# A change to a kernel

A Trainium2 kernel in raw Bass for eight cores. Each change is traced through the code before it is run; then its result is given, and at the end why.

## The inputs

From the reference program:

~~~python
kernel_name = 'mk_seq_preln_d1_jaxref_1024_80472a'
def setup_inputs(seed: int = 0):
    np.random.seed(seed)
    _w = jnp.asarray
    def _L0_attn_setup():
        import jax, jax.numpy as jnp
        import numpy as np
        B, S, D, H, DH, FF = (4, 4096, 1024, 16, 64, 4096)
        EPS = 1e-06
        def _layer_norm(x, g, b):
            m = jnp.mean(x, axis=-1, keepdims=True)
            v = jnp.mean(jnp.square(x - m), axis=-1, keepdims=True)
            return (x - m) * jax.lax.rsqrt(v + 1e-05) * g + b
        key = jax.random.key(seed)
        ks = jax.random.split(key, 8)
        s = 0.02
        return {'src': jax.random.normal(ks[0], (B, S, D), dtype=jnp.float32), 'Wq': jax.random.normal(ks[1], (D, H * DH), dtype=jnp.float32) * s, 'bq': jnp.zeros((H * DH,), jnp.float32), 'Wk': jax.random.normal(ks[2], (D, H * DH), dtype=jnp.float32) * s, 'bk': jnp.zeros((H * DH,), jnp.float32), 'Wv': jax.random.normal(ks[3], (D, H * DH), dtype=jnp.float32) * s, 'bv': jnp.zeros((H * DH,), jnp.float32), 'Wo': jax.random.normal(ks[4], (H * DH, D), dtype=jnp.float32) * s, 'bo': jnp.zeros((D,), jnp.float32), 'W1': jax.random.normal(ks[5], (D, FF), dtype=jnp.float32) * s, 'b1': jnp.zeros((FF,), jnp.float32), 'W2': jax.random.normal(ks[6], (FF, D), dtype=jnp.float32) * s, 'b2': jnp.zeros((D,), jnp.float32), 'g1': jnp.ones((D,), jnp.float32), 'be1': jnp.zeros((D,), jnp.float32), 'g2': jnp.ones((D,), jnp.float32), 'be2': jnp.zeros((D,), jnp.float32)}
    _L0_attn_in = _L0_attn_setup()
    def _L0_ffn_setup():
        import jax, jax.numpy as jnp
        import numpy as np
        R = 64
        key = jax.random.key(seed)
        k1, k2, k3 = jax.random.split(key, 3)
        B, S, D_IN, D_OUT = (8, 4096, 1024, 1024)
        x = jax.random.normal(k1, (B, S, D_IN), dtype=jnp.float32)
        weight = jax.random.normal(k2, (D_OUT, D_IN), dtype=jnp.float32) * (1.0 / np.sqrt(D_IN))
        disha = jax.random.normal(k3, (R, D_OUT), dtype=jnp.float32) * 0.01
        return {'x': x, 'weight': weight, 'disha': disha}
    _L0_ffn_in = _L0_ffn_setup()
    _d = {
        "L0_attn_src": _L0_attn_in["src"],
        "L0_attn_Wq": _L0_attn_in["Wq"],
        "L0_attn_bq": _L0_attn_in["bq"],
        "L0_attn_Wk": _L0_attn_in["Wk"],
        "L0_attn_bk": _L0_attn_in["bk"],
        "L0_attn_Wv": _L0_attn_in["Wv"],
        "L0_attn_bv": _L0_attn_in["bv"],
        "L0_attn_Wo": _L0_attn_in["Wo"],
        "L0_attn_bo": _L0_attn_in["bo"],
        "L0_attn_W1": _L0_attn_in["W1"],
        "L0_attn_b1": _L0_attn_in["b1"],
        "L0_attn_W2": _L0_attn_in["W2"],
        "L0_attn_b2": _L0_attn_in["b2"],
        "L0_attn_g1": _L0_attn_in["g1"],
        "L0_attn_be1": _L0_attn_in["be1"],
        "L0_attn_g2": _L0_attn_in["g2"],
        "L0_attn_be2": _L0_attn_in["be2"],
        "L0_ffn_weight": _L0_ffn_in["weight"],
        "L0_ffn_disha": _L0_ffn_in["disha"],
    }
    _x0 = _d["L0_attn_src"]
    _d["L0_attn_src"] = jax.random.normal(jax.random.fold_in(jax.random.key(seed), 1), (8, 4096, 1024), dtype=_x0.dtype)
    del _x0
    return _d
~~~

## The kernel

This version passes the check below. Parts that the changes do not touch are left out, as marked.

~~~python
import contextlib
import numpy as np
import ml_dtypes
import concourse.bass as bass
import concourse.mybir as mybir
from concourse.bass_utils import run_bass_kernel_spmd
F32 = mybir.dt.float32
BF16 = mybir.dt.bfloat16
U8 = mybir.dt.uint8
AF = mybir.ActivationFunctionType
ALU = mybir.AluOpType
S, D, P, T, H, DH, FF = 4096, 1024, 128, 32, 16, 64, 4096
NCH = D // P
NFCH = FF // P
NSUP = T // 2
NG = T // 4
HALF = 512
EPS_LN = 1e-5
EPS_Z = 1e-6
BF = np.dtype(ml_dtypes.bfloat16)
def build_nc():
    nc = bass.Bass("TRN2", target_bir_lowering=False, dynamic_dma_scratch_size=2048)
    x_d = nc.dram_tensor("x", [S, D], F32, kind="ExternalInput").ap()
    wq_d = nc.dram_tensor("Wq", [D, D], F32, kind="ExternalInput").ap()
    wk_d = nc.dram_tensor("Wk", [D, D], F32, kind="ExternalInput").ap()
    wv_d = nc.dram_tensor("Wv", [D, D], F32, kind="ExternalInput").ap()
    wo_d = nc.dram_tensor("Wo", [D, D], F32, kind="ExternalInput").ap()
    w1_d = nc.dram_tensor("W1", [D, FF], F32, kind="ExternalInput").ap()
    w2_d = nc.dram_tensor("W2", [FF, D], F32, kind="ExternalInput").ap()
    wf_d = nc.dram_tensor("WfT", [D, D], F32, kind="ExternalInput").ap()
    dsh_d = nc.dram_tensor("disha2", [P, D], F32, kind="ExternalInput").ap()
    bqc_d = nc.dram_tensor("bqc", [P, NCH], F32, kind="ExternalInput").ap()
    bvc_d = nc.dram_tensor("bvc", [P, NCH], F32, kind="ExternalInput").ap()
    b1_d = nc.dram_tensor("b1c", [P, NFCH], F32, kind="ExternalInput").ap()
    bkb_d = nc.dram_tensor("bkr", [P, D], F32, kind="ExternalInput").ap()
    bob_d = nc.dram_tensor("bor", [P, D], F32, kind="ExternalInput").ap()
    b2b_d = nc.dram_tensor("b2r", [P, D], F32, kind="ExternalInput").ap()
    g1_d = nc.dram_tensor("g1r", [P, D], F32, kind="ExternalInput").ap()
    be1_d = nc.dram_tensor("be1r", [P, D], F32, kind="ExternalInput").ap()
    g2_d = nc.dram_tensor("g2r", [P, D], F32, kind="ExternalInput").ap()
    be2_d = nc.dram_tensor("be2r", [P, D], F32, kind="ExternalInput").ap()
    idb_d = nc.dram_tensor("identb", [P, P], BF16, kind="ExternalInput").ap()
    one_d = nc.dram_tensor("onesb", [P, P], BF16, kind="ExternalInput").ap()
    out_d = nc.dram_tensor("out", [S, D], F32, kind="ExternalOutput").ap()
    qt_d = nc.dram_tensor("qt_s", [NSUP, P, 2 * D], BF16, kind="Internal").ap()
    xb_d = nc.dram_tensor("xb_s", [T, P, D], F32, kind="Internal").ap()
    ARENA = 227072
    es = contextlib.ExitStack()
    with es:
        arena = es.enter_context(nc.sbuf_tensor("arena", [P, ARENA], U8))
        av = arena.ap()
        def VF(off, n):
            return av[:, off:off + 4 * n].bitcast(F32)
        def VB(off, n):
            return av[:, off:off + 2 * n].bitcast(BF16)
        def chunks(v):
            return v.rearrange("p (c s) -> p c s", c=NCH)
        w2_v = [VB(2048 * c, D) for c in range(NFCH)]
        REG = [65536 + 16384 * r for r in range(6)]
# ... lines 60 to 66 left out
        W = 163840
        srcT = [chunks(VB(REG[3], NCH * 512)), chunks(VB(REG[3] + 8192, NCH * 512)),
                chunks(VB(W + 53248, NCH * 512))]
        xbuf = [VF(W, D), VF(W + 4096, D)]
        zf = VF(W + 8192, D)
        kacc = VF(W + 12288, D)
        xbst = VF(W + 16384, D)
        be2b = VF(W + 20480, D)
        kbf = [VB(W + 24576, D), VB(W + 26624, D)]
        vbf = [VB(W + 28672, D), VB(W + 30720, D)]
        srcbf = [VB(W + 32768, D), VB(W + 34816, D)]
        kahi, kalo = srcbf
        qst = VB(W + 36864, 4 * D).rearrange("p (u c s) -> p u c s", u=4, c=NCH)
        bk1b = VF(W + 45056, D)
        eq = [VB(W + 49152, 512), VB(W + 50176, 512)]
        ebf = VB(W + 51200, D)
        slot = [VF(W + 4096 * k, D) for k in range(6)]
        g1b, be1b = VF(W + 24576, D), VF(W + 28672, D)
        bob = VB(W + 32768, D)
        nb = VB(W + 34816, D)
        g2b = VF(W + 36864, D)
        dsh2 = g2b
        x1T = [chunks(VB(W + 45056, NCH * 256)), chunks(VB(W + 40960, NCH * 256))]
        hT = [VB(W + 49152 + 512 * k, 256) for k in range(3)]
        qs = VB(W + 51200, 2 * D).rearrange("p (u c s) -> p u c s", u=2, c=NCH)
        qs1 = VB(W + 20480, 2 * D).rearrange("p (u c s) -> p u c s", u=2, c=NCH)
# ... lines 93 to 102 left out
        bqc, bq1c = VF(o + 1024, NCH), VF(o + 1056, NCH)
# ... lines 104 to 115 left out
        psY = es.enter_context(nc.psum_tensor("psY", [P, 2048], F32))
        psH = es.enter_context(nc.psum_tensor("psH", [P, 1024], F32))
        psS = es.enter_context(nc.psum_tensor("psS", [P, 1024], F32))
# ... lines 119 to 122 left out
        sbf = [psS.ap().bitcast(BF16)[:, 1024 * k:1024 * (k + 1)] for k in range(2)]
        psT = sbf[1]
        ps_ks = sbank[1][:, 0:NCH]
        def sema(name):
            return es.enter_context(nc.semaphore(name))
        s_id, s_const, s_rows = sema("id_in"), sema("const_in"), sema("rows_in")
        s_wk, s_wv, s_wq, s_wo = sema("wk_in"), sema("wv_in"), sema("wq_in"), sema("wo_in")
        s_w2, s_w1 = sema("w2_in"), [sema("w1_in%d" % j) for j in range(4)]
        s_x = [sema("x_in0"), sema("x_in1")]
        s_xbst = sema("xb_out")
        s_qst, s_q = sema("qt_out"), sema("qt_in")
        s_q1, s_g1, s_g2, s_bo, s_b2 = (sema("qt1_in"), sema("g1_in"), sema("g2_in"),
                                        sema("bo_in"), sema("b2_in"))
        s_xs, s_xb = [sema("xs_in0"), sema("xs_in1")], sema("xb_in")
        s_wf, s_dsh = [sema("wf_in0"), sema("wf_in1")], sema("dsh_in")
        s_out = [sema("out0"), sema("out1")]
        a_mem, a_bn, a_var, a_ln, a_rstd = (sema("a_mem"), sema("a_bn"), sema("a_var"),
                                            sema("a_ln"), sema("a_rstd"))
        a_src, a_tr, a_ev, a_k, a_v, a_z = (sema("a_src"), sema("a_tr"), sema("a_ev"),
                                            sema("a_k"), sema("a_v"), sema("a_z"))
        a_ke, a_kb, a_vb, a_kv, a_ks, a_xb = (sema("a_ke"), sema("a_kb"), sema("a_vb"),
                                              sema("a_kv"), sema("a_ks"), sema("a_xb"))
        a_q, a_qe, a_qm, a_qt = sema("a_q"), sema("a_qe"), sema("a_qm"), sema("a_qt")
        f_hi, f_lo, f_ks, f_kc, f_kv, f_kvz, f_ksz = (
            sema("f_hi"), sema("f_lo"), sema("f_ks"), sema("f_kc"), sema("f_kv"), sema("f_kvz"),
            sema("f_ksz"))
        f_nm, f_m, f_me, f_md, f_den, f_ln, f_z, f_q, f_mem = (
            sema("f_nm"), sema("f_m"), sema("f_me"), sema("f_md"), sema("f_den"), sema("f_ln"),
            sema("f_z"), sema("f_q"), sema("f_mem"))
        b_h, b_g, b_y, b_yd = sema("b_h"), sema("b_g"), sema("b_y"), sema("b_yd")
# ... lines 153 to 164 left out
        def home(j, sub):
            return slot[2 * (j % 3) + sub]
        def side(j):
            return slot[2 * ((j + 2) % 3) + 1]
        def ring(j, k):
            return slot[2 * (j % 3) + 1][:, HALF * (k % 2):HALF * (k % 2 + 1)]
        def qbuf(j):
            return qs1 if j == 1 else qs
        q_last = [sbank[0], ybank[2], sbank[0], ybank[3]]
        def q_bank(n):
            return sbank[0] if n < NCH * (NG - 2) else q_last[n % 4]
        def sync_a(sy):
# ... lines 177 to 191 left out
        def pool_a(gp):
            def x_be2(t):
                gp.wait_ge(s_x[t % 2], 16 * (t // 2 + 1))
                if t >= 1:
                    gp.wait_ge(s_xbst, 16 * t)
                else:
                    gp.wait_ge(s_rows, 64)
                gp.tensor_tensor(xbst[:, :], xbuf[t % 2][:, :], be2b[:, :], ALU.add).then_inc(a_xb, 1)
            def k_sum(t):
                gp.wait_ge(a_kb, t + 1)
                if t == 0:
                    gp.tensor_copy(kacc[:, :], kbf[0][:, :]).then_inc(a_ks, 1)
                else:
                    gp.wait_ge(a_ks, t)
                    gp.tensor_tensor(kacc[:, :], kacc[:, :], kbf[t % 2][:, :],
                                     ALU.add).then_inc(a_ks, 1)
            for w in range(NCH):
                gp.dma_start(wk_v[:, w, :], wk_d[w * P:(w + 1) * P, :]).then_inc(s_wk, 16)
# ... lines 210 to 213 left out
            x_be2(0)
            x_be2(1)
            for t in range(T):
                if t + 2 < T:
                    x_be2(t + 2)
                k_sum(t)
                gp.dma_start(w2_v[t][:, :], w2_d[t * P:(t + 1) * P, :]).then_inc(s_w2, 16)
                if t < NCH:
                    gp.dma_start(wo_v[:, t, :], wo_d[t * P:(t + 1) * P, :]).then_inc(s_wo, 16)
                elif t < 2 * NCH:
                    w = t - NCH
                    gp.dma_start(w1_v[0][:, w, :],
                                 w1_d[w * P:(w + 1) * P, 0:D]).then_inc(s_w1[0], 16)
        def q_exp(sc, n):
            c = n % NCH
            sc.wait_ge(a_q, n + 1)
            if n >= 2:
                sc.wait_ge(a_qt, n - 1)
            sc.activation(eq[n % 2][:, :], q_bank(n), AF.Exp, bias=bqc[:, c:c + 1]).then_inc(a_qe, 1)
        def q_store(eng, g):
            eng.wait_ge(a_qt, NCH * (g + 1))
            for u in range(2):
                eng.dma_start(qt_d[2 * g + u],
                              qst[:, 2 * u:2 * u + 2, :, :].rearrange("p u c s -> p (u c s)")
                              ).then_inc(s_qst, 16)
        def act_a(sc):
            def rstd(t):
                sc.wait_ge(a_var, t + 1)
                sc.activation(r0c[:, t:t + 1], r0c[:, t:t + 1], AF.Ln, bias=EPS_LN).then_inc(a_ln, 1)
                sc.wait_ge(a_ln, t + 1)
                sc.activation(r0c[:, t:t + 1], r0c[:, t:t + 1], AF.Exp,
                              scale=-0.5).then_inc(a_rstd, 1)
            def k_exp(t):
                sc.wait_ge(a_z, t + 1)
                if t >= 1:
                    sc.wait_ge(a_kb, t)
                sc.activation(ebf[:, :], zf[:, :], AF.Exp, bias=-1.0).then_inc(a_ke, 1)
            def v_out(t):
                sc.wait_ge(a_v, t + 1)
                if t >= 2:
                    sc.wait_ge(a_kv, t - 1)
                sc.activation(vbf[t % 2][:, :], psV, AF.Copy).then_inc(a_vb, 1)
            sc.wait_ge(a_mem, 3)
            for t in range(3):
                rstd(t)
            for t in range(T):
                if t + 3 < T:
                    rstd(t + 3)
                if t >= 8 and t % 4 == 0:
                    q_store(sc, t // 4 - 2)
                k_exp(t)
                if 4 <= t < T - 4:
                    q_exp(sc, 2 * (t - 4))
                v_out(t)
                if 4 <= t < T - 4:
                    q_exp(sc, 2 * (t - 4) + 1)
        def q_out(v, n):
            g, c = n // NCH, n % NCH
            v.wait_ge(a_qe, n + 1)
            v.tensor_scalar(eq[n % 2][:, :], eq[n % 2][:, :], 1.0, None, ALU.min).then_inc(a_qm, 1)
            v.wait_ge(a_qm, n + 1)
            if c == 0 and g >= 1:
                v.wait_ge(s_qst, 32 * g)
            v.scalar_tensor_tensor(qst[:, :, c, :], q_bank(n).rearrange("p (u s) -> p u s", u=4),
                                   bq1c[:, c:c + 1],
                                   eq[n % 2][:, :].rearrange("p (u s) -> p u s", u=4),
                                   ALU.add, ALU.max).then_inc(a_qt, 1)
        def dve_a(v):
            def stats(t):
                p = t % 2
                v.wait_ge(s_x[p], 16 * (t // 2 + 1))
                if t >= 2:
                    v.wait_ge(a_var, t - 1)
                v.bn_stats(bnst[p][:, 0, :], xbuf[p][:, 0:512])
                v.bn_stats(bnst[p][:, 1, :], xbuf[p][:, 512:1024]).then_inc(a_bn, 1)
                v.wait_ge(a_bn, t + 1)
                v.bn_aggr(mrc[:, :, t], bnst[p][:, :, :]).then_inc(a_var, 1)
            def norm(t):
                if t >= 2:
                    v.wait_ge(a_tr, t - 1)
                v.wait_ge(a_rstd, t + 1)
                v.tensor_scalar(srcbf[t % 2][:, :], xbuf[t % 2][:, :], m0c[:, t:t + 1],
                                r0c[:, t:t + 1], ALU.subtract, ALU.mult).then_inc(a_src, 1)
            def evac(t):
                g, lo = t // 4, (t % 4) * P
                v.wait_ge(a_tr, t + 1)
                if g >= 3:
                    v.wait_ge(a_q, NCH * (g - 2))
                v.tensor_copy(srcT[g % 3][:, :, lo:lo + P], chunks(psT)).then_inc(a_ev, 1)
            def k_in(t):
                v.wait_ge(a_k, t + 1)
                if t >= 1:
                    v.wait_ge(a_kb, t)
                else:
                    v.wait_ge(a_mem, 6)
                v.tensor_tensor(zf[:, :], psK, bk1b[:, :], ALU.add).then_inc(a_z, 1)
            def k_out(t):
                v.wait_ge(a_ke, t + 1)
                if t >= 2:
                    v.wait_ge(a_kv, t - 1)
                    v.wait_ge(a_ks, t - 1)
                v.scalar_tensor_tensor(kbf[t % 2][:, :], ebf[:, :], 1.0, zf[:, :], ALU.min,
                                       ALU.max).then_inc(a_kb, 1)
            v.memset(ec[:, 0:1], EPS_LN).then_inc(a_mem, 1)
            v.memset(km1[:, 0:1], -1.0).then_inc(a_mem, 1)
            v.memset(kez[:, 0:1], EPS_Z).then_inc(a_mem, 1)
            v.memset(mhc[:, 0:1], -0.5).then_inc(a_mem, 1)
            stats(0)
            stats(1)
            norm(0)
            norm(1)
            v.wait_ge(s_const, 32)
            v.tensor_scalar(bk1b[:, :], bk1b[:, :], 1.0, None, ALU.add).then_inc(a_mem, 1)
            v.tensor_scalar(bq1c[:, :], bqc[:, :], 1.0, None, ALU.add).then_inc(a_mem, 1)
            evac(0)
            stats(2)
            for t in range(T):
                if t + 1 < T:
                    evac(t + 1)
                if t + 2 < T:
                    norm(t + 2)
                if t + 3 < T:
                    stats(t + 3)
                k_in(t)
                k_out(t)
                if 4 <= t < T - 4:
                    q_out(v, 2 * (t - 4))
                    q_out(v, 2 * (t - 4) + 1)
        def q_proj(te, n):
            g, c = n // NCH, n % NCH
            if n < NCH * (NG - 2):
                if n >= 1:
                    te.wait_ge(a_qt, n)
            elif n % 2 == 0:
                te.wait_ge(a_qt, n - 1 if n > NCH * (NG - 2) else n)
            elif n < NCH * (NG - 2) + 4:
                te.wait_ge(a_vb, T)
            else:
                te.wait_ge(a_qt, n - 3)
            for w in range(NCH):
                ii = te.matmul(q_bank(n), wq_v[:, w, c * P:(c + 1) * P], srcT[g % 3][:, w, :],
                               start=(w == 0), stop=(w == NCH - 1))
            ii.then_inc(a_q, 1)
        def kv_sum(te, t):
            te.wait_ge(a_kb, t + 1)
            te.wait_ge(a_vb, t + 1)
            for c in range(NCH):
                ii = te.matmul(psH[:, c * P:(c + 1) * P], vbf[t % 2][:, c * P:(c + 1) * P],
                               kbf[t % 2][:, c * P:(c + 1) * P],
                               start=(t == 0 and c in (0, 4)), stop=(t == T - 1 and c in (3, 7)))
            ii.then_inc(a_kv, 1)
        def pe_a(te):
            def src_tr(t):
                te.wait_ge(a_src, t + 1)
                if t >= 1:
                    te.wait_ge(a_ev, t)
                else:
                    te.wait_ge(s_id, 16)
                for c in range(NCH):
                    ii = te.transpose(psT[:, c * P:(c + 1) * P],
                                      srcbf[t % 2][:, c * P:(c + 1) * P], identb[:, :])
                ii.then_inc(a_tr, 1)
            def proj(t, ps, wgt, done):
                lo = (t % 4) * P
                for w in range(NCH):
                    for nh in range(2):
                        ii = te.matmul(ps[:, nh * 512:(nh + 1) * 512],
                                       srcT[(t // 4) % 3][:, w, lo:lo + P],
                                       wgt[:, w, nh * 512:(nh + 1) * 512],
                                       start=(w == 0), stop=(w == NCH - 1))
                ii.then_inc(done, 1)
            src_tr(0)
            for t in range(T):
                if t + 1 < T:
                    src_tr(t + 1)
                te.wait_ge(a_ev, t + 1)
                if t == 0:
                    te.wait_ge(s_wk, 16 * NCH)
# ... lines 392 to 407 left out
        def x_in(sy, j, sub):
            sy.dma_start(home(j, sub)[:, :], x_d[(2 * j + sub) * P:(2 * j + sub + 1) * P, :]
                         ).then_inc(s_xs[sub], 16)
        def src_norm(sc, j, sub):
            t = 2 * j + sub
            sc.wait_ge(s_xs[sub], 16 * (j + 1))
            sc.activation(home(j, sub)[:, :], home(j, sub)[:, :], AF.Identity,
                          bias=nm0c[:, t:t + 1], scale=r0c[:, t:t + 1]).then_inc(b_src, 1)
        def bo_add(gp, j, sub):
            gp.wait_ge(b_src, 2 * j + sub + 1)
            gp.tensor_tensor(home(j, sub)[:, :], home(j, sub)[:, :], bob[:, :],
                             ALU.add).then_inc(b_bo, 1)
        def attn(te, j, sub, nh, bank):
            for c in range(NCH):
                ii = te.matmul(bank, qbuf(j)[:, sub, c, :],
                               m_v[:, c, nh * HALF:(nh + 1) * HALF], start=(c == 0),
                               stop=(c == NCH - 1))
            ii.then_inc(b_at, 1)
        def t_add(v, j, sub, nh, bank):
            half = home(j, sub)[:, nh * HALF:(nh + 1) * HALF]
            v.wait_ge(b_at, 4 * j + 2 * sub + nh + 1)
            v.wait_ge(b_bo, 2 * j + sub + 1)
            v.tensor_tensor(half, bank, half, ALU.add).then_inc(b_t, 1)
        def t_stats(v, j, sub):
            n = 2 * j + sub + 1
            v.wait_ge(b_t, 2 * n)
            v.bn_stats(bnst[sub][:, 0, :], home(j, sub)[:, 0:512])
            v.bn_stats(bnst[sub][:, 1, :], home(j, sub)[:, 512:1024]).then_inc(b_bnt, 1)
            v.wait_ge(b_bnt, n)
            v.bn_aggr(mvt[sub][:, :], bnst[sub][:, :, :]).then_inc(b_mvt, 1)
        def t_rstd(gp, j, sub):
            gp.wait_ge(b_mvt, 2 * j + sub + 1)
            gp.tensor_scalar(rt[sub][:, :], mvt[sub][:, 1:2], EPS_LN, None,
                             ALU.add).then_inc(b_et, 1)
            gp.wait_ge(b_et, 2 * j + sub + 1)
            gp.tensor_tensor(rt[sub][:, :], rt[sub][:, :], mhc[:, :], ALU.pow).then_inc(b_rt, 1)
        def x1(v, j, sub):
            n, hm = 2 * j + sub + 1, home(j, sub)
            v.wait_ge(b_mvt, n)
            v.scalar_tensor_tensor(hm[:, :], hm[:, :], mvt[sub][:, 0:1], g1b[:, :], ALU.subtract,
                                   ALU.mult).then_inc(b_gt, 1)
            v.wait_ge(b_gt, n)
            v.wait_ge(b_rt, n)
            v.scalar_tensor_tensor(hm[:, :], hm[:, :], rt[sub][:, 0:1], be1b[:, :], ALU.mult,
                                   ALU.add).then_inc(b_x1, 1)
        def x1_cast(sc, j, sub):
            sc.wait_ge(b_x1, 2 * j + sub + 1)
            if sub == 1:
                sc.wait_ge(b_tx, 2 * j + 1)
            elif j >= 2:
                sc.wait_ge(b_tn, 2 * (j - 1))
            elif j == 1:
                sc.wait_ge(b_tx, 2)
            sc.activation(nb[:, :], home(j, sub)[:, :], AF.Copy).then_inc(b_x1b, 1)
        def b2_add(gp, j, sub):
            gp.wait_ge(b_x1b, 2 * j + sub + 1)
            gp.tensor_tensor(home(j, sub)[:, :], home(j, sub)[:, :], b2b[:, :],
                             ALU.add).then_inc(b_b2, 1)
        def x1_tr(te, j, sub, bank):
            te.wait_ge(b_x1b, 2 * j + sub + 1)
            for c in range(NCH):
                ii = te.transpose(bank[:, c * P:(c + 1) * P], nb[:, c * P:(c + 1) * P],
                                  identb[:, :])
            ii.then_inc(b_tx, 1)
        def x1_out(sc, j, sub, bank):
            sc.wait_ge(b_tx, 2 * j + sub + 1)
            if j >= 2:
                sc.wait_ge(b_h, NFCH * (j - 1))
            elif j == 1:
                sc.wait_ge(s_qst, 32 * NG)
            sc.activation(x1T[j % 2][:, :, sub * P:(sub + 1) * P], chunks(bank),
                          AF.Copy).then_inc(b_xT, 1)
        def den(te, j, k, bank, done):
            for c in (2 * k, 2 * k + 1):
                lo = 256 * (c % 2)
                ii = te.matmul(bank[:, lo:lo + 256].rearrange("p (u s) -> p u s", u=2),
                               ksb[:, c, :], qbuf(j)[:, :, c, :], start=(c % 2 == 0),
                               stop=(c % 2 == 1))
            ii.then_inc(done, 1)
        def den_out(sc, j, k, bank):
            sc.wait_ge(b_den, 4 * (j - 2) + k + 1)
            if k >= 2:
                sc.wait_ge(b_qh, 4 * (j - 2) + k - 1)
            elif j >= 3:
                sc.wait_ge(s_out[1], 16 * (j - 2))
            sc.activation(ring(j, k), bank, AF.Identity, bias=EPS_Z).then_inc(b_de, 1)
        def q_hat(v, j, k, z, done):
            pair = qbuf(j)[:, :, 2 * k:2 * k + 2, :].rearrange("p u c s -> p c u s")
            v.tensor_tensor(pair, pair, z.rearrange("p (c u s) -> p c u s", c=2, u=2),
                            ALU.mult).then_inc(done, 1)
        def q_scale(v, j, k):
            n = 4 * (j - 2) + k + 1
            v.wait_ge(b_de, n)
            v.reciprocal(ring(j, k), ring(j, k)).then_inc(b_rc, 1)
            v.wait_ge(b_rc, n)
            q_hat(v, j, k, ring(j, k), b_qh)
        def xb_in(sy, j, sub):
            sy.dma_start(side(j)[:, :], xb_d[2 * j + sub]).then_inc(s_xb, 16)
        def u_add(v, j, k):
            half = home(j, k // 2)[:, (k % 2) * HALF:(k % 2 + 1) * HALF]
            v.wait_ge(b_yd, 4 * j + k + 1)
            v.wait_ge(b_b2, 2 * j + k // 2 + 1)
            v.tensor_tensor(half, ybank[k], half, ALU.add).then_inc(b_u, 1)
        def u_stats(v, j, sub):
            n = 2 * j + sub + 1
            v.wait_ge(b_u, 2 * n)
            v.bn_stats(bnst[2 + sub][:, 0, :], home(j, sub)[:, 0:512])
            v.bn_stats(bnst[2 + sub][:, 1, :], home(j, sub)[:, 512:1024]).then_inc(b_bnu, 1)
            v.wait_ge(b_bnu, n)
            v.bn_aggr(mvu[sub][:, :], bnst[2 + sub][:, :, :]).then_inc(b_mvu, 1)
        def u_rstd(gp, j, sub):
            gp.wait_ge(b_mvu, 2 * j + sub + 1)
            gp.tensor_scalar(ru[sub][:, :], mvu[sub][:, 1:2], EPS_LN, None,
                             ALU.add).then_inc(b_eu, 1)
            gp.wait_ge(b_eu, 2 * j + sub + 1)
            gp.tensor_tensor(ru[sub][:, :], ru[sub][:, :], mhc[:, :], ALU.pow).then_inc(b_ru, 1)
        def u_gain(v, j, sub):
            hm = home(j, sub)
            if j == 0 and sub == 0:
                v.wait_ge(s_g2, 16)
            v.wait_ge(b_mvu, 2 * j + sub + 1)
            v.scalar_tensor_tensor(hm[:, :], hm[:, :], mvu[sub][:, 0:1], g2b[:, :], ALU.subtract,
                                   ALU.mult).then_inc(b_gu, 1)
        def xa(v, j, sub):
# ... lines 532 to 535 left out
            v.scalar_tensor_tensor(hm[:, :], hm[:, :], ru[sub][:, 0:1], side(j)[:, :], ALU.mult,
                                   ALU.add).then_inc(b_xa, 1)
            v.wait_ge(b_xa, n)
            v.bn_stats(bnst[4 + sub][:, 0, :], hm[:, 0:512])
# ... lines 540 to 542 left out
        def x_rstd(gp, j, sub):
            gp.wait_ge(b_mvx, 2 * j + sub + 1)
            gp.tensor_scalar(rx[sub][:, :], mvx[sub][:, 1:2], EPS_LN, None,
                             ALU.add).then_inc(b_ex, 1)
            gp.wait_ge(b_ex, 2 * j + sub + 1)
            gp.tensor_tensor(rx[sub][:, :], rx[sub][:, :], mhc[:, :], ALU.pow).then_inc(b_rx, 1)
        def n_norm(v, j, sub):
            n = 2 * j + sub + 1
            v.wait_ge(b_rx, n)
            if sub == 0:
                v.wait_ge(b_tx, min(2 * j + 4, 2 * NSUP))
            else:
                v.wait_ge(b_tn, 2 * j + 1)
            v.tensor_scalar(nb[:, :], home(j, sub)[:, :], mvx[sub][:, 0:1], rx[sub][:, 0:1],
                            ALU.subtract, ALU.mult).then_inc(b_n, 1)
        def n_tr(te, j, sub, bank):
            te.wait_ge(b_n, 2 * j + sub + 1)
            for c in range(NCH):
                ii = te.transpose(bank[:, c * P:(c + 1) * P], nb[:, c * P:(c + 1) * P],
                                  identb[:, :])
            ii.then_inc(b_tn, 1)
        def n_out(sc, j, sub, bank):
            n = 2 * j + sub + 1
            sc.wait_ge(b_tn, n)
            if n >= 2:
                sc.wait_ge(b_wf, 2 * (n - 1))
            sc.activation(nT[:, :, :], chunks(bank), AF.Copy).then_inc(b_nT, 1)
        def final(te, j, sub, nh, bank):
            te.wait_ge(b_nT, 2 * j + sub + 1)
            for c in range(NCH):
                ii = te.matmul(bank, nT[:, c, :], wf_v[:, c, nh * HALF:(nh + 1) * HALF],
                               start=(c == 0), stop=(c == NCH - 1))
            ii.then_inc(b_wf, 1)
        def o_add(v, j, sub, nh, bank):
            half = home(j, sub)[:, nh * HALF:(nh + 1) * HALF]
            v.wait_ge(b_wf, 4 * j + 2 * sub + nh + 1)
            v.tensor_tensor(half, bank, half, ALU.add).then_inc(b_o, 1)
        def o_store(sy, j, sub):
            t = 2 * j + sub
            sy.wait_ge(b_o, 2 * t + 2)
            sy.dma_start(out_d[t * P:(t + 1) * P, :], home(j, sub)[:, :]).then_inc(s_out[sub], 16)
# ... lines 584 to 587 left out
        def sync_f(sy):
            sy.wait_ge(a_src, T)
            sy.wait_ge(a_xb, T)
            x_in(sy, 0, 0)
            x_in(sy, 0, 1)
            sy.wait_ge(a_kb, T)
            sy.wait_ge(a_q, Q0)
            sy.dma_start(qs[:, :, :, :].rearrange("p u c s -> p (u c s)"), qt_d[0]
                         ).then_inc(s_q, 16)
            sy.dma_start(qs1[:, :, :, :].rearrange("p u c s -> p (u c s)"), qt_d[1]
                         ).then_inc(s_q1, 16)
            sy.wait_ge(a_kv, T)
            sy.wait_ge(a_ks, T)
            sy.dma_start(g1b[:, :], g1_d).then_inc(s_g1, 16)
            sy.dma_start(be1b[:, :], be1_d).then_inc(s_g1, 16)
            sy.wait_ge(f_lo, 1)
            sy.wait_ge(f_kvz, 2)
            sy.wait_ge(b_src, 2)
            x_in(sy, 1, 0)
            x_in(sy, 1, 1)
            q_store(sy, NG - 2)
            q_store(sy, NG - 1)
            sy.wait_ge(s_xbst, 16 * T)
        def pool_f(gp):
            gp.wait_ge(a_mem, 6)
            gp.wait_ge(a_k, T)
            for w in range(NCH):
                gp.dma_start(w1_v[1][:, w, :],
                             w1_d[w * P:(w + 1) * P, D:2 * D]).then_inc(s_w1[1], 16)
            gp.wait_ge(a_q, Q0)
            gp.dma_start(b2b[:, :], b2b_d).then_inc(s_b2, 16)
            gp.wait_ge(f_ks, 1)
            gp.dma_start(bob[:, :], bob_d).then_inc(s_bo, 16)
            gp.wait_ge(s_bo, 16)
            bo_add(gp, 0, 0)
            bo_add(gp, 0, 1)
            gp.wait_ge(f_m, 16)
            for w in range(NCH):
                gp.dma_start(w1_v[2][:, w, :],
                             w1_d[w * P:(w + 1) * P, 2 * D:3 * D]).then_inc(s_w1[2], 16)
            t_rstd(gp, 0, 0)
            bo_add(gp, 1, 0)
            t_rstd(gp, 0, 1)
            bo_add(gp, 1, 1)
            gp.wait_ge(s_b2, 16)
            b2_add(gp, 0, 0)
            b2_add(gp, 0, 1)
            gp.wait_ge(a_q, NCH * NG)
            for w in range(NCH):
                gp.dma_start(w1_v[3][:, w, :],
                             w1_d[w * P:(w + 1) * P, 3 * D:4 * D]).then_inc(s_w1[3], 16)
        def act_f(sc):
            def m_out(j):
                c, nh = j // 2, j % 2
                sc.wait_ge(f_m, j + 1)
                sc.activation(m_v[:, c, nh * HALF:(nh + 1) * HALF], mbank[j % 4],
                              AF.Copy).then_inc(f_me, 1)
            def z_inv(j, k, bank):
                n = 4 * j + k + 1
                sc.wait_ge(f_den, n)
                if n >= 3:
                    sc.wait_ge(f_q, n - 2)
                sc.activation(zring[k % 2], bank, AF.Ln, bias=EPS_Z).then_inc(f_ln, 1)
                sc.wait_ge(f_ln, n)
                sc.activation(zring[k % 2], zring[k % 2], AF.Exp, scale=-1.0).then_inc(f_z, 1)
            q_exp(sc, Q0)
            q_exp(sc, Q0 + 1)
# ... lines 655 to 678 left out
        def dve_f(v):
            def m_out(j):
                c, nh = j // 2, j % 2
                v.wait_ge(f_m, j + 1)
                v.tensor_copy(m_v[:, c, nh * HALF:(nh + 1) * HALF], mbank[j % 4]).then_inc(f_md, 1)
            def z_mul(j, k):
                v.wait_ge(f_z, 4 * j + k + 1)
                q_hat(v, j, k, zring[k % 2], f_q)
            v.wait_ge(a_q, Q0)
            v.memset(kvz[:, :], 0.0).then_inc(f_mem, 1)
            v.memset(ksb[:, :, :], 0.0).then_inc(f_mem, 1)
# ... lines 690 to 692 left out
            v.wait_ge(a_ks, T)
            v.wait_ge(a_tr, T)
            v.tensor_copy(kahi[:, :], kacc[:, :]).then_inc(f_hi, 1)
            v.wait_ge(f_hi, 1)
# ... lines 697 to 704 left out
            for r in range(2):
# ... lines 706 to 712 left out
                v.tensor_tensor(kzp[a:b, :, a:b], kvp[a:b, :, a:b], ztmp[a:b, :, a:b],
                                ALU.add).then_inc(f_kvz, 1)
            for n in range(3, 6):
                q_out(v, Q0 + n)
# ... lines 717 to 733 left out
        def pe_f(te):
            def m_proj(j):
# ... lines 736 to 739 left out
                elif j >= 4:
                    te.wait_ge(f_me if j % 2 == 0 else f_md, (j - 4) // 2 + 1)
                te.matmul(mbank[j % 4], kvz[:, c * P:(c + 1) * P],
                          wo_v[:, c, nh * HALF:(nh + 1) * HALF], start=True,
# ... lines 744 to 749 left out
            te.wait_ge(a_z, T)
            te.wait_ge(a_ev, T)
            for nh in range(2):
                for part in (kahi, kalo):
# ... lines 754 to 764 left out
            for k in range(4):
                if k == 0:
                    te.wait_ge(s_q, 16)
                    te.wait_ge(f_kc, 1)
                    te.wait_ge(f_ksz, 2)
                else:
                    te.wait_ge(f_ln, k)
                den(te, 0, k, sbank[1], f_den)
                for j in range(4 * k, 4 * k + 4):
# ... lines 774 to 784 left out
            q_proj(te, Q0 + 12)
            te.wait_ge(s_q1, 16)
            te.wait_ge(b_t, 2)
            den(te, 1, 0, ybank[0], f_den)
            x1_tr(te, 0, 0, sbf[1])
            for k in range(1, 4):
                q_proj(te, Q0 + 12 + k)
                if k >= 2:
                    te.wait_ge(f_ln, 4 + k - 1)
                den(te, 1, k, ybank[k % 2], f_den)
            te.wait_ge(b_xT, 1)
            x1_tr(te, 0, 1, sbf[1])
        def sync_b(sy, i):
            if i == 0:
                sy.wait_ge(s_qst, 32 * NG)
                sy.dma_start(dsh2[:, :], dsh_d).then_inc(s_dsh, 16)
                sy.wait_ge(f_q, 8)
                for h in range(16):
                    c, lo = h // 2, HALF * (h % 2)
                    if h >= 2:
                        sy.wait_ge(b_ws, h - 1)
                    sy.dma_start(zring[h % 2], wf_d[c * P:(c + 1) * P, lo:lo + HALF]
                                 ).then_inc(s_wf[h % 2], 16)
                sy.wait_ge(b_ws, 16)
                sy.dma_start(g2b[:, :], g2_d).then_inc(s_g2, 16)
            else:
                sy.wait_ge(b_xa, 2 * i - 1)
                xb_in(sy, i - 1, 1)
                if i + 1 < NSUP:
                    sy.wait_ge(b_xa, 2 * i)
                    x_in(sy, i + 1, 1)
                o_store(sy, i - 1, 0)
                o_store(sy, i - 1, 1)
            if i + 2 < NSUP:
                if i >= 1:
                    sy.wait_ge(s_out[0], 16 * i)
                x_in(sy, i + 2, 0)
                sy.wait_ge(b_at, 4 * (i + 2) if i >= 1 else 4)
                sy.dma_start(qs[:, :, :, :].rearrange("p u c s -> p (u c s)"), qt_d[i + 2]
                             ).then_inc(s_q, 16)
                sy.wait_ge(b_qh, 4 * (i + 1))
            else:
                sy.wait_ge(s_out[1], 16 * i)
            xb_in(sy, i, 0)
        def pool_b(gp, i):
            def w_sum(h):
                c, lo = h // 2, HALF * (h % 2)
                gp.wait_ge(s_wf[h % 2], 16 * (h // 2 + 1))
                if h == 0:
                    gp.wait_ge(s_dsh, 16)
                gp.tensor_tensor(wf_v[:, c, lo:lo + HALF], zring[h % 2], dsh2[:, lo:lo + HALF],
                                 ALU.add).then_inc(b_ws, 1)
            if i == 0:
                t_rstd(gp, 1, 0)
# ... lines 839 to 861 left out
        def y_done(n):
            return n + 1 - (n + 1) // NFCH
        def act_b(sc, i):
            pre, post, far = i + 1 < NSUP, i >= 1, i + 2 < NSUP
            for c in range(NFCH):
                n = NFCH * i + c
                sc.wait_ge(b_h, n + 1)
                if n == 0:
                    sc.wait_ge(a_qt, NCH * NG)
                if n >= 3:
                    if c == 2:
# ... lines 873 to 875 left out
                sc.activation(hT[n % 3][:, :], hbank[n % 2], AF.Gelu,
                              bias=b1c[:, c:c + 1]).then_inc(b_g, 1)
                if c == 9 and post:
                    n_out(sc, i - 1, 0, sbf[0])
# ... lines 880 to 934 left out
                for k in range(4):
                    q_scale(v, i + 2, k)
        def y_step(te, n):
            i, c = n // NFCH, n % NFCH
            te.wait_ge(b_g, n + 1)
            if n == 0:
                te.wait_ge(s_w2, 16 * NFCH)
                te.wait_ge(f_ln, 8)
                te.wait_ge(a_qt, NCH * NG)
            for k in range(4):
                if c == 0 and i >= 1:
                    te.wait_ge(b_u, 4 * (i - 1) + k + 1)
                ii = te.matmul(ybank[k], hT[n % 3][:, (k // 2) * P:(k // 2 + 1) * P],
                               w2_v[c][:, (k % 2) * HALF:(k % 2 + 1) * HALF], start=(c == 0),
                               stop=(c == NFCH - 1))
                if c == NFCH - 1:
                    ii.then_inc(b_yd, 1)
            if c < NFCH - 1:
                ii.then_inc(b_y, 1)
        def pe_b(te, i):
            pre, post, far = i + 1 < NSUP, i >= 1, i + 2 < NSUP
            for c in range(NFCH):
# ... lines 957 to 969 left out
                if c == 0 and pre:
                    if i >= 1:
                        te.wait_ge(b_qh, 4 * i)
                        te.wait_ge(b_de, 4 * i)
                    else:
                        te.wait_ge(f_q, 8)
                        te.wait_ge(a_qt, NCH * NG)
                    attn(te, i + 1, 0, 0, sbank[0])
                if c == 1 and pre:
                    attn(te, i + 1, 0, 1, sbank[1])
                if c == 8 and post:
                    te.wait_ge(b_t, 4 * (i + 1) + 1 if pre else 4 * NSUP)
                    te.wait_ge(b_xT, 2 * i + 2)
                    n_tr(te, i - 1, 0, sbf[0])
# ... lines 984 to 1012 left out
                if c == 21 and far:
                    te.wait_ge(s_q, 16 * (i + 2))
                    te.wait_ge(b_t, 4 * (i + 1) + 4)
                    den(te, i + 2, 0, sbank[1], b_den)
# ... lines 1017 to 1030 left out
        LAST = NSUP - 1
        def sync_e(sy):
            sy.wait_ge(b_xa, 2 * LAST + 1)
            xb_in(sy, LAST, 1)
            o_store(sy, LAST, 0)
            o_store(sy, LAST, 1)
            sy.wait_ge(s_out[0], 16 * NSUP)
            sy.wait_ge(s_out[1], 16 * NSUP)
        def pool_e(gp):
            u_rstd(gp, LAST, 0)
            u_rstd(gp, LAST, 1)
            x_rstd(gp, LAST, 0)
            x_rstd(gp, LAST, 1)
        def act_e(sc):
            n_out(sc, LAST, 0, sbf[0])
            n_out(sc, LAST, 1, sbf[1])
# ... lines 1047 to 1075 left out
            def _(sy):
                sync_a(sy)
                sync_f(sy)
                for i in range(NSUP):
                    sync_b(sy, i)
                sync_e(sy)
            @blk.gpsimd
            def _(gp):
                pool_a(gp)
                pool_f(gp)
                for i in range(NSUP):
                    pool_b(gp, i)
                pool_e(gp)
            @blk.scalar
            def _(sc):
                act_a(sc)
                act_f(sc)
                for i in range(NSUP):
                    act_b(sc, i)
                act_e(sc)
            @blk.vector
            def _(v):
                dve_a(v)
                dve_f(v)
                for i in range(NSUP):
                    dve_b(v, i)
                dve_e(v)
            @blk.tensor
            def _(te):
                pe_a(te)
                pe_f(te)
                for i in range(NSUP):
                    pe_b(te, i)
                pe_e(te)
    return nc
def kernel(**inputs):
    x = np.asarray(inputs["L0_attn_src"], dtype=np.float32)
    B = x.shape[0]
    w = {k: np.asarray(v, dtype=np.float32) for k, v in inputs.items()}
    def rows(name):
        return np.ascontiguousarray(np.broadcast_to(w[name], (P, D)))
    def cols(name, n):
        return np.ascontiguousarray(w[name].reshape(n, P).T)
# ... lines 1119 to 1141 left out
~~~

## The check

Each version is built for the chip and then run in the instruction-level simulator with its race detector on. The run must end, and the outputs must be finite and agree with the reference within bounds. A version can fail by a data race, a semaphore race, a deadlock, NaN or inf, wrong values, a read of memory that it has not written, or a refusal by the build. The simulator fills memory that was never written with NaN and refuses most reads of bytes that still belong to an earlier tile.

## Change 1, to the kernel above

~~~diff
--- before.py
+++ after.py
@@ -42,7 +42,7 @@
     idb_d = nc.dram_tensor("identb", [P, P], BF16, kind="ExternalInput").ap()
     one_d = nc.dram_tensor("onesb", [P, P], BF16, kind="ExternalInput").ap()
     out_d = nc.dram_tensor("out", [S, D], F32, kind="ExternalOutput").ap()
-    qt_d = nc.dram_tensor("qt_s", [NSUP, P, 2 * D], BF16, kind="Internal").ap()
+    qt_d = nc.dram_tensor("qt_s", [NSUP, P, 2, NCH, P], BF16, kind="Internal").ap()
     xb_d = nc.dram_tensor("xb_s", [T, P, D], F32, kind="Internal").ap()
     ARENA = 227072
     es = contextlib.ExitStack()
@@ -76,7 +76,9 @@
         vbf = [VB(W + 28672, D), VB(W + 30720, D)]
         srcbf = [VB(W + 32768, D), VB(W + 34816, D)]
         kahi, kalo = srcbf
-        qst = VB(W + 36864, 4 * D).rearrange("p (u c s) -> p u c s", u=4, c=NCH)
+        qst = [VB(W + 36864 + 4096 * h, 2 * D).rearrange("p (u c s) -> p u c s", u=4, c=4)
+               for h in range(2)]
+        zq = [VB(2048 * 31, 512), VB(2048 * 31 + 1024, 512)]
         bk1b = VF(W + 45056, D)
         eq = [VB(W + 49152, 512), VB(W + 50176, 512)]
         ebf = VB(W + 51200, D)
@@ -130,7 +132,7 @@
         s_w2, s_w1 = sema("w2_in"), [sema("w1_in%d" % j) for j in range(4)]
         s_x = [sema("x_in0"), sema("x_in1")]
         s_xbst = sema("xb_out")
-        s_qst, s_q = sema("qt_out"), sema("qt_in")
+        s_qst, s_q = [sema("qt_out0"), sema("qt_out1")], sema("qt_in")
         s_q1, s_g1, s_g2, s_bo, s_b2 = (sema("qt1_in"), sema("g1_in"), sema("g2_in"),
                                         sema("bo_in"), sema("b2_in"))
         s_xs, s_xb = [sema("xs_in0"), sema("xs_in1")], sema("xb_in")
@@ -142,7 +144,7 @@
                                             sema("a_k"), sema("a_v"), sema("a_z"))
         a_ke, a_kb, a_vb, a_kv, a_ks, a_xb = (sema("a_ke"), sema("a_kb"), sema("a_vb"),
                                               sema("a_kv"), sema("a_ks"), sema("a_xb"))
-        a_q, a_qe, a_qm, a_qt = sema("a_q"), sema("a_qe"), sema("a_qm"), sema("a_qt")
+        a_q, a_qe, a_qt = sema("a_q"), sema("a_qe"), sema("a_qt")
         f_hi, f_lo, f_ks, f_kc, f_kv, f_kvz, f_ksz = (
             sema("f_hi"), sema("f_lo"), sema("f_ks"), sema("f_kc"), sema("f_kv"), sema("f_kvz"),
             sema("f_ksz"))
@@ -217,7 +219,8 @@
                 if t + 2 < T:
                     x_be2(t + 2)
                 k_sum(t)
-                gp.dma_start(w2_v[t][:, :], w2_d[t * P:(t + 1) * P, :]).then_inc(s_w2, 16)
+                if t < NFCH - 1:
+                    gp.dma_start(w2_v[t][:, :], w2_d[t * P:(t + 1) * P, :]).then_inc(s_w2, 16)
                 if t < NCH:
                     gp.dma_start(wo_v[:, t, :], wo_d[t * P:(t + 1) * P, :]).then_inc(s_wo, 16)
                 elif t < 2 * NCH:
@@ -229,13 +232,14 @@
             sc.wait_ge(a_q, n + 1)
             if n >= 2:
                 sc.wait_ge(a_qt, n - 1)
-            sc.activation(eq[n % 2][:, :], q_bank(n), AF.Exp, bias=bqc[:, c:c + 1]).then_inc(a_qe, 1)
-        def q_store(eng, g):
-            eng.wait_ge(a_qt, NCH * (g + 1))
+            sc.activation(eq[n % 2][:, :], q_bank(n), AF.Exp, bias=bqc[:, c:c + 1])
+            sc.activation(zq[n % 2][:, :], q_bank(n), AF.Identity,
+                          bias=bq1c[:, c:c + 1]).then_inc(a_qe, 1)
+        def q_store(eng, g, h):
+            eng.wait_ge(a_qt, NCH * g + 4 * (h + 1))
             for u in range(2):
-                eng.dma_start(qt_d[2 * g + u],
-                              qst[:, 2 * u:2 * u + 2, :, :].rearrange("p u c s -> p (u c s)")
-                              ).then_inc(s_qst, 16)
+                eng.dma_start(qt_d[2 * g + u][:, :, 4 * h:4 * h + 4, :],
+                              qst[h][:, 2 * u:2 * u + 2, :, :]).then_inc(s_qst[h], 16)
         def act_a(sc):
             def rstd(t):
                 sc.wait_ge(a_var, t + 1)
@@ -253,14 +257,27 @@
                 if t >= 2:
                     sc.wait_ge(a_kv, t - 1)
                 sc.activation(vbf[t % 2][:, :], psV, AF.Copy).then_inc(a_vb, 1)
+            def evac(t):
+                g, lo = t // 4, (t % 4) * P
+                sc.wait_ge(a_tr, t + 1)
+                if g >= 3:
+                    sc.wait_ge(a_q, NCH * (g - 2))
+                sc.activation(srcT[g % 3][:, :, lo:lo + P], chunks(psT), AF.Copy).then_inc(a_ev, 1)
             sc.wait_ge(a_mem, 3)
-            for t in range(3):
-                rstd(t)
+            rstd(0)
+            rstd(1)
+            evac(0)
             for t in range(T):
-                if t + 3 < T:
-                    rstd(t + 3)
-                if t >= 8 and t % 4 == 0:
-                    q_store(sc, t // 4 - 2)
+                if t + 1 < T:
+                    evac(t + 1)
+                if t + 2 < T:
+                    rstd(t + 2)
+                if t >= 7 and t % 4 == 3:
+                    q_store(sc, t // 4 - 1, 0)
+                if t >= 9 and t % 4 == 1:
+                    q_store(sc, t // 4 - 2, 1)
+                if t == 4:
+                    sc.wait_ge(a_mem, 6)
                 k_exp(t)
                 if 4 <= t < T - 4:
                     q_exp(sc, 2 * (t - 4))
@@ -270,14 +287,12 @@
         def q_out(v, n):
             g, c = n // NCH, n % NCH
             v.wait_ge(a_qe, n + 1)
-            v.tensor_scalar(eq[n % 2][:, :], eq[n % 2][:, :], 1.0, None, ALU.min).then_inc(a_qm, 1)
-            v.wait_ge(a_qm, n + 1)
-            if c == 0 and g >= 1:
-                v.wait_ge(s_qst, 32 * g)
-            v.scalar_tensor_tensor(qst[:, :, c, :], q_bank(n).rearrange("p (u s) -> p u s", u=4),
-                                   bq1c[:, c:c + 1],
-                                   eq[n % 2][:, :].rearrange("p (u s) -> p u s", u=4),
-                                   ALU.add, ALU.max).then_inc(a_qt, 1)
+            if c % 4 == 0 and g >= 1:
+                v.wait_ge(s_qst[c // 4], 32 * g)
+            v.scalar_tensor_tensor(qst[c // 4][:, :, c % 4, :],
+                                   eq[n % 2][:, :].rearrange("p (u s) -> p u s", u=4), 1.0,
+                                   zq[n % 2][:, :].rearrange("p (u s) -> p u s", u=4),
+                                   ALU.min, ALU.max).then_inc(a_qt, 1)
         def dve_a(v):
             def stats(t):
                 p = t % 2
@@ -294,12 +309,6 @@
                 v.wait_ge(a_rstd, t + 1)
                 v.tensor_scalar(srcbf[t % 2][:, :], xbuf[t % 2][:, :], m0c[:, t:t + 1],
                                 r0c[:, t:t + 1], ALU.subtract, ALU.mult).then_inc(a_src, 1)
-            def evac(t):
-                g, lo = t // 4, (t % 4) * P
-                v.wait_ge(a_tr, t + 1)
-                if g >= 3:
-                    v.wait_ge(a_q, NCH * (g - 2))
-                v.tensor_copy(srcT[g % 3][:, :, lo:lo + P], chunks(psT)).then_inc(a_ev, 1)
             def k_in(t):
                 v.wait_ge(a_k, t + 1)
                 if t >= 1:
@@ -325,31 +334,29 @@
             v.wait_ge(s_const, 32)
             v.tensor_scalar(bk1b[:, :], bk1b[:, :], 1.0, None, ALU.add).then_inc(a_mem, 1)
             v.tensor_scalar(bq1c[:, :], bqc[:, :], 1.0, None, ALU.add).then_inc(a_mem, 1)
-            evac(0)
             stats(2)
             for t in range(T):
-                if t + 1 < T:
-                    evac(t + 1)
                 if t + 2 < T:
                     norm(t + 2)
-                if t + 3 < T:
-                    stats(t + 3)
                 k_in(t)
                 k_out(t)
                 if 4 <= t < T - 4:
                     q_out(v, 2 * (t - 4))
+                if t + 3 < T:
+                    stats(t + 3)
+                if 4 <= t < T - 4:
                     q_out(v, 2 * (t - 4) + 1)
         def q_proj(te, n):
             g, c = n // NCH, n % NCH
             if n < NCH * (NG - 2):
                 if n >= 1:
-                    te.wait_ge(a_qt, n)
+                    te.wait_ge(a_qe, n)
             elif n % 2 == 0:
-                te.wait_ge(a_qt, n - 1 if n > NCH * (NG - 2) else n)
+                te.wait_ge(a_qe, n - 1 if n > NCH * (NG - 2) else n)
             elif n < NCH * (NG - 2) + 4:
                 te.wait_ge(a_vb, T)
             else:
-                te.wait_ge(a_qt, n - 3)
+                te.wait_ge(a_qe, n - 3)
             for w in range(NCH):
                 ii = te.matmul(q_bank(n), wq_v[:, w, c * P:(c + 1) * P], srcT[g % 3][:, w, :],
                                start=(w == 0), stop=(w == NCH - 1))
@@ -474,7 +481,8 @@
             if j >= 2:
                 sc.wait_ge(b_h, NFCH * (j - 1))
             elif j == 1:
-                sc.wait_ge(s_qst, 32 * NG)
+                sc.wait_ge(s_qst[0], 32 * NG)
+                sc.wait_ge(s_qst[1], 32 * NG)
             sc.activation(x1T[j % 2][:, :, sub * P:(sub + 1) * P], chunks(bank),
                           AF.Copy).then_inc(b_xT, 1)
         def den(te, j, k, bank, done):
@@ -592,21 +600,21 @@
             x_in(sy, 0, 1)
             sy.wait_ge(a_kb, T)
             sy.wait_ge(a_q, Q0)
-            sy.dma_start(qs[:, :, :, :].rearrange("p u c s -> p (u c s)"), qt_d[0]
-                         ).then_inc(s_q, 16)
-            sy.dma_start(qs1[:, :, :, :].rearrange("p u c s -> p (u c s)"), qt_d[1]
-                         ).then_inc(s_q1, 16)
+            sy.dma_start(qs[:, :, :, :], qt_d[0]).then_inc(s_q, 16)
+            sy.dma_start(qs1[:, :, :, :], qt_d[1]).then_inc(s_q1, 16)
             sy.wait_ge(a_kv, T)
             sy.wait_ge(a_ks, T)
             sy.dma_start(g1b[:, :], g1_d).then_inc(s_g1, 16)
             sy.dma_start(be1b[:, :], be1_d).then_inc(s_g1, 16)
             sy.wait_ge(f_lo, 1)
+            q_store(sy, NG - 2, 0)
             sy.wait_ge(f_kvz, 2)
             sy.wait_ge(b_src, 2)
             x_in(sy, 1, 0)
             x_in(sy, 1, 1)
-            q_store(sy, NG - 2)
-            q_store(sy, NG - 1)
+            q_store(sy, NG - 2, 1)
+            q_store(sy, NG - 1, 0)
+            q_store(sy, NG - 1, 1)
             sy.wait_ge(s_xbst, 16 * T)
         def pool_f(gp):
             gp.wait_ge(a_mem, 6)
@@ -633,6 +641,9 @@
             b2_add(gp, 0, 0)
             b2_add(gp, 0, 1)
             gp.wait_ge(a_q, NCH * NG)
+            gp.wait_ge(a_qt, NCH * NG)
+            gp.dma_start(w2_v[NFCH - 1][:, :],
+                         w2_d[(NFCH - 1) * P:NFCH * P, :]).then_inc(s_w2, 16)
             for w in range(NCH):
                 gp.dma_start(w1_v[3][:, w, :],
                              w1_d[w * P:(w + 1) * P, 3 * D:4 * D]).then_inc(s_w1[3], 16)
@@ -796,7 +807,8 @@
             x1_tr(te, 0, 1, sbf[1])
         def sync_b(sy, i):
             if i == 0:
-                sy.wait_ge(s_qst, 32 * NG)
+                sy.wait_ge(s_qst[0], 32 * NG)
+                sy.wait_ge(s_qst[1], 32 * NG)
                 sy.dma_start(dsh2[:, :], dsh_d).then_inc(s_dsh, 16)
                 sy.wait_ge(f_q, 8)
                 for h in range(16):
@@ -820,8 +832,7 @@
                     sy.wait_ge(s_out[0], 16 * i)
                 x_in(sy, i + 2, 0)
                 sy.wait_ge(b_at, 4 * (i + 2) if i >= 1 else 4)
-                sy.dma_start(qs[:, :, :, :].rearrange("p u c s -> p (u c s)"), qt_d[i + 2]
-                             ).then_inc(s_q, 16)
+                sy.dma_start(qs[:, :, :, :], qt_d[i + 2]).then_inc(s_q, 16)
                 sy.wait_ge(b_qh, 4 * (i + 1))
             else:
                 sy.wait_ge(s_out[1], 16 * i)
@@ -938,9 +949,11 @@
             i, c = n // NFCH, n % NFCH
             te.wait_ge(b_g, n + 1)
             if n == 0:
+                te.wait_ge(s_w2, 16 * (NFCH - 1))
+                te.wait_ge(f_ln, 8)
+                te.wait_ge(a_qe, NCH * NG)
+            if n == NFCH - 1:
                 te.wait_ge(s_w2, 16 * NFCH)
-                te.wait_ge(f_ln, 8)
-                te.wait_ge(a_qt, NCH * NG)
             for k in range(4):
                 if c == 0 and i >= 1:
                     te.wait_ge(b_u, 4 * (i - 1) + k + 1)
@@ -973,7 +986,7 @@
                         te.wait_ge(b_de, 4 * i)
                     else:
                         te.wait_ge(f_q, 8)
-                        te.wait_ge(a_qt, NCH * NG)
+                        te.wait_ge(a_qe, NCH * NG)
                     attn(te, i + 1, 0, 0, sbank[0])
                 if c == 1 and pre:
                     attn(te, i + 1, 0, 1, sbank[1])
~~~

### Trace

1. The hunks, in order.
   - `qt_d` becomes [16, 128, 2, 8, 128].
   - `qst` is split into two halves of 4096 bytes at W+36864 and W+40960. `zq` is new, at bytes 63488 and 64512.
   - `s_qst` becomes two semaphores, and `a_qm` goes.
   - `pool_a` leaves out the load of `w2_v[31]`.
   - `q_exp` gains an Identity pass into `zq`. `q_store` takes a half h.
   - `act_a` takes over `evac`, has a new `rstd` order, new `q_store` conditions and a wait on `a_mem` 6.
   - `q_out` becomes one instruction.
   - `dve_a` loses `evac`, and `stats(t + 3)` moves.
   - `q_proj` waits on `a_qe`. `x1_out` and `sync_b` wait on both `s_qst`. `sync_f` stores by halves.
   - `pool_f` loads `w2_v[31]`, `y_step` splits its `s_w2` wait, and `pe_b` swaps `a_qt` for `a_qe`.

2. Shapes. A half of `qst` is 4*4*128 = 2048 bf16, which is 4096 bytes. The halves end at W+45056, where `bk1b` starts. A store moves `qst[h][:, 2*u:2*u+2, :, :]`, [128, 2, 4, 128], into `qt_d[..][:, :, 4h:4h+4, :]`, the same shape. The partition is dim 0 on the SBUF side, and the innermost dim is 128 contiguous elements. Loads use [128, 2, 8, 128] on both sides. The shapes agree.

3. Does `zq` share bytes with a live tile? `w2_v[31]` covers 63488 to 65535, exactly the two `zq` buffers of 1024 bytes. `pool_a` skips t=31. `pool_f` loads it after `a_qt` reaches 64, when the last `q_out` has read `zq`. That closes the overlap.

4. `q_exp` and `q_out`. `q_exp(n)` for n >= 2 waits `a_qt` >= n-1, so `q_out(n-2)` has finished with `eq[n % 2]` and `zq[n % 2]`. Both activations run on one engine, whose queue the Trainium skill ("PSUM — Partial Sum Buffer") calls strict FIFO. `a_qe` rides on the second. `q_out` computes max(min(e, 1), z+1), the former value apart from a bf16 rounding of z+1. Its operands are bf16 in SBUF starting at partition 0, legal for the Vector engine.

5. Is `bq1c` written before the Identity reads it? `a_mem` receives four memsets and two `tensor_scalar`, so 6 covers `bq1c`. `sc.wait_ge(a_mem, 6)` stands at t=4, before `q_exp(sc, 0)`.

6. `q_proj` on `a_qe`. Only ScalarE now reads the Q bank, so `a_qe` >= n frees `sbank[0]`. In the tail, n=50 waits for 49, meaning `q_exp(48)` is done. n=53 waits for 50, meaning `q_exp(49)` has left `ybank[2]`. The bank reuse is ordered.

7. Can the moved `evac` stall the start? ACT runs `rstd(0)`, `rstd(1)`, `evac(0)`. DVE runs `stats(0)`, `stats(1)`, `norm(0)`, `norm(1)`, so `a_src` reaches 2 and `src_tr(0)` can raise `a_tr` to 1. In trip 0, `evac(1)` needs `a_tr` 2, which needs `a_src` 2 and `a_ev` 1. `rstd(2)` then needs `a_var` 3 from `stats(2)`, before the DVE loop. `norm(2)` follows. No cycle here.

8. A middle trip, t=11. `evac(12)` has g=3 and waits `a_q` >= 8. ACT has by then taken `q_exp` up to n = 13, at t=10, so `a_q` is at least 14. `rstd(13)` needs `stats(13)`, issued in DVE trip 10 between two `q_out` calls. The first call is n=12, whose `q_exp` is in ACT trip 10. This also progresses.

9. Do the `q_store` waits in `act_a` match the Q blocks already made? In the loop, `q_exp` runs n = 2(t-4) and 2(t-4)+1 only for 4 <= t < 28, so the last is n=47.
   - t=7: `q_store(sc, 0, 0)` waits `a_qt` 4. n=3 was taken in trip 5.
   - t=9: `q_store(sc, 0, 1)` waits 8. n=7 was taken in trip 7.
   - t=27: `q_store(sc, 5, 0)` waits 44. n=43 was taken in trip 25.
   - t=29: `q_store(sc, 5, 1)` waits 48. n=47 was taken in trip 27.
   - t=31: the condition `t >= 7 and t % 4 == 3` holds and g = 31//4 - 1 = 6, so the wait is 8*6 + 4*1 = 52.

10. Who can bring `a_qt` to 52 at t=31? Its only increment is in `q_out`, and the 52nd is `q_out(51)`, after `v.wait_ge(a_qe, 52)`. `a_qe` is incremented only in `q_exp` on ScalarE. At t=31 ScalarE has run n=0 to 47, so `a_qe` is 48. The calls `q_exp(sc, Q0)` and onward stand in `act_f`, which the scalar block calls after `act_a`. Q0's definition is not printed, yet whatever its value, no further `q_exp` comes between trip 27 and this wait. ScalarE waits for a value that needs its own later instructions. `a_qt` stops at 48.

11. Does the old code reach such a trip? It used t % 4 == 0 with g = t//4 - 2. Its last was t=28, g=5, wait 48, which n=47 meets. The new h=0 rule adds a seventh trip, while `sync_f` also has `q_store(sy, NG - 2, 0)`, the same half of group 6. The duplicate confirms that the t=31 store has no place in the schedule.

12. The effect on the others. ScalarE never reaches `k_exp(31)`, so `a_ke` stays at 31. DVE halts in `k_out(31)` on `a_ke` >= 32, Pool in `k_sum(31)` on `a_kb` 32, and SP in `sync_f` on `a_kb` T at the latest.

13. The `s_w2` wait. `y_step` n=0 waits 16*31 = 496, while Pool may already have issued the 32nd load with no wait on `s_w2`. The Trainium skill ("DMA: Bandwidth & Descriptors") says two DMAs in flight on one semaphore can fill each other's count. This is a possible semaphore race, but it sits in phase B, after `act_f`, and so beyond the stall.

14. Unprinted parts of `act_f`, `dve_f` and `pe_f` cannot change step 10, because ScalarE must leave `act_a` first and its printed body is complete.

15. Weighing. The stall at ScalarE t=31 happens on every schedule and precedes the place where the `s_w2` ambiguity could matter. The forecast is a deadlock: `q_store(sc, 6, 0)` should wait for ever for `a_qt` 52 with the count at 48.

Verdict before the run: it deadlocks (chance of passing: 2 in 100).

### Result

The version deadlocked.

~~~text
DeadlockException: Deadlock detected!
simulate(): machine quiescent with 5 timeline(s) still parked — deadlock:
  Core 0: ACT waits for DVE, DVE waits for ACT.
  Core 0: ACT is stuck at I-1927 (EventSemaphore, just before kernel.py:241): a_qt (Sem150) is 48 and must be >= 52. DVE I-4736 (TensorScalarPtr, kernel.py:292) would add 1, but comes 16 instructions after I-4720, where DVE is stuck; 15 more instructions would add to it.
  Core 0: DVE is stuck at I-4720 (EventSemaphore, just before kernel.py:324): a_ke (Sem142) is 31 and must be >= 32. ACT I-1932 (Activation, kernel.py:254) would add 1, but comes 5 instructions after I-1927, where ACT is stuck.
  Core 0: SP is stuck at I-182 (EventSemaphore, just before kernel.py:603): a_kb (Sem143) is 31 and must be >= 32. DVE I-4723 (TensorScalarPtr, kernel.py:324) would add 1, but comes 3 instructions after I-4720, where DVE is stuck.
  Core 0: PL is stuck at I-718 (EventSemaphore, just before kernel.py:208): a_kb (Sem143) is 31 and must be >= 32. DVE I-4723 (TensorScalarPtr, kernel.py:324) would add 1, but comes 3 instructions after I-4720, where DVE is stuck.
  Core 0: PE is stuck at I-8673 (EventSemaphore, just before kernel.py:368): a_kb (Sem143) is 31 and must be >= 32. DVE I-4723 (TensorScalarPtr, kernel.py:324) would add 1, but comes 3 instructions after I-4720, where DVE is stuck.
~~~

## Trying a fix

Steps 9 to 11 found it: ACT's `a_qt` 48 against 52 is the extra `q_store(sc, 6, 0)` at t=31. Excluding that trip leaves the half to `sync_f`. For step 13's separate doubt about `s_w2`, Pool also waits for 496 before the last load.

~~~diff
--- before.py
+++ after.py
@@ -273,5 +273,5 @@
                 if t + 2 < T:
                     rstd(t + 2)
-                if t >= 7 and t % 4 == 3:
+                if 7 <= t < T - 4 and t % 4 == 3:
                     q_store(sc, t // 4 - 1, 0)
                 if t >= 9 and t % 4 == 1:
@@ -643,4 +643,5 @@
             gp.wait_ge(a_q, NCH * NG)
             gp.wait_ge(a_qt, NCH * NG)
+            gp.wait_ge(s_w2, 16 * (NFCH - 1))
             gp.dma_start(w2_v[NFCH - 1][:, :],
                          w2_d[(NFCH - 1) * P:NFCH * P, :]).then_inc(s_w2, 16)
~~~

The last h=0 store in `act_a` is now t=27 with wait 44, and each `s_qst` half totals 256. The 32nd `s_w2` increment follows the 31 counted by 496, and Pool waits only on loads already issued. The remaining risk is phase F: `sync_f` waits for `a_qt` 52 before `x_in(sy, 1, 0)`, which is safe only if the unprinted order of `act_f` likely puts `q_exp` 51 earlier. A pass is more likely than not. Chance of passing: 82 in 100.

The patched version passed the check.

The run confirms that the bound at t=27 removes the stall and that phase F completes, where the forecast guessed at left-out lines. It was not run on a chip. The bound cures the fault and keeps the change. The Pool wait orders the last `w2_v` load after the 31 earlier ones and has no part in the stall.

## Why change 1 failed

The deciding rule comes from the code and the message confirms it: a stream cannot wait for a count that needs its own later instructions. Before the change, the `t % 4 == 0` stores stopped at a group whose Q blocks the same loop had made. A chip would hang as well, since the increments are missing by program order and not by timing; that is not run.

The trace in hindsight. The forecast was right. Step 10 decided it, after step 9 evaluated the condition at t=31. Step 12 foresaw the parked waits on `a_ke` and `a_kb`; the message adds PE on `a_kb`.

Step 10 noted that the definition of `Q0` is left out but did not need it. Step 14 set aside left-out lines on sound grounds.

Step 13's doubt is not settled by the first run. The first stopped before the 496 wait in `y_step`. The patched version makes Pool wait for 496 before it issues the 32nd load, so that increment is ordered after those that the wait counted. Whether the loads could fill each other's count on a chip is not run.

To carry over. When stores or waits are moved to a new residue of the loop counter, evaluate the condition at the last trips and compare each wait with the last increment the same loop can bring about. If the missing increments depend on later code of the waiting engine, the wait never ends.
